# Re-timing the end of the attention pipeline: slots of the last value group and of the last chunk's normalise and split steps

A Trainium2 kernel in raw Bass, reviewed for correctness before it was run.

## The reference

~~~python
import numpy as np
import jax
import jax.numpy as jnp
def _softmax(x, axis=-1):
    return jax.nn.softmax(x, axis=axis)
def _gelu(x):
    return jax.nn.gelu(x, approximate=True)
def _silu(x):
    return jax.nn.silu(x)
def _sigmoid(x):
    return jax.nn.sigmoid(x)
def _layernorm(x, axis=-1, eps=1e-05):
    m = jnp.mean(x, axis=axis, keepdims=True)
    v = jnp.var(x, axis=axis, keepdims=True)
    return (x - m) / jnp.sqrt(v + eps)
def _scatter_add(tgt, idx, src, axis=0):
    return tgt.at[idx].add(src)
def _segment_sum(src, seg, n):
    return jax.ops.segment_sum(src, seg, n)
kernel_name = 'mk_seq_preln_d1_jaxref_r4_fe9ed5'
def setup_inputs(seed: int=0):
    np.random.seed(seed)
    _w = jnp.asarray
    def _L0_attn_setup():
        import jax, jax.numpy as jnp
        import numpy as np
        MODEL_DIM = 256
        NUM_HEADS = 16
        HEAD_DIM = MODEL_DIM // NUM_HEADS
        WINDOW_SIZE = 64
        BATCH = 1
        SEQ_LEN = 1024
        def local_causal_bias(seq_len, window_size, dtype):
            i = jnp.arange(seq_len)[:, None]
            j = jnp.arange(seq_len)[None, :]
            allowed = (j <= i) & (j > i - window_size)
            neg_inf = jnp.array(-jnp.inf, dtype=dtype)
            return jnp.where(allowed, jnp.array(0.0, dtype=dtype), neg_inf)
        key = jax.random.key(seed)
        k_h, k_q, k_k, k_v, k_o = jax.random.split(key, 5)
        s = 1.0 / np.sqrt(MODEL_DIM)
        hidden = jax.random.normal(k_h, (BATCH, SEQ_LEN, MODEL_DIM), dtype=jnp.float32)
        Wq = jax.random.normal(k_q, (MODEL_DIM, MODEL_DIM), dtype=jnp.float32) * s
        Wk = jax.random.normal(k_k, (MODEL_DIM, MODEL_DIM), dtype=jnp.float32) * s
        Wv = jax.random.normal(k_v, (MODEL_DIM, MODEL_DIM), dtype=jnp.float32) * s
        Wo = jax.random.normal(k_o, (MODEL_DIM, MODEL_DIM), dtype=jnp.float32) * s
        return {'hidden': hidden, 'Wq': Wq, 'Wk': Wk, 'Wv': Wv, 'Wo': Wo}
    _L0_attn_in = _L0_attn_setup()
    def _L0_ffn_setup():
        import jax, jax.numpy as jnp
        import numpy as np
        EPS = 1e-05
        def _quantize(W):
            gamma = jnp.mean(jnp.abs(W))
            return jnp.clip(jnp.round(W / (gamma + EPS)), -1.0, 1.0)
        key = jax.random.key(seed)
        k_x, k_w1, k_b1, k_w2, k_b2 = jax.random.split(key, 5)
        n_embd = 256
        d_ff = 4 * n_embd
        B, S = (4, 1024)
        bound1 = 1.0 / np.sqrt(n_embd)
        bound2 = 1.0 / np.sqrt(d_ff)
        x = jax.random.normal(k_x, (B, S, n_embd), dtype=jnp.float32)
        W1 = jax.random.uniform(k_w1, (d_ff, n_embd), jnp.float32, -bound1, bound1)
        b1 = jax.random.uniform(k_b1, (d_ff,), jnp.float32, -bound1, bound1)
        W2 = jax.random.uniform(k_w2, (n_embd, d_ff), jnp.float32, -bound2, bound2)
        b2 = jax.random.uniform(k_b2, (n_embd,), jnp.float32, -bound2, bound2)
        return {'x': x, 'W1': W1, 'b1': b1, 'W2': W2, 'b2': b2}
    _L0_ffn_in = _L0_ffn_setup()
    _d = {'L0_attn_hidden': _L0_attn_in['hidden'], 'L0_attn_Wq': _L0_attn_in['Wq'], 'L0_attn_Wk': _L0_attn_in['Wk'], 'L0_attn_Wv': _L0_attn_in['Wv'], 'L0_attn_Wo': _L0_attn_in['Wo'], 'L0_ffn_W1': _L0_ffn_in['W1'], 'L0_ffn_b1': _L0_ffn_in['b1'], 'L0_ffn_W2': _L0_ffn_in['W2'], 'L0_ffn_b2': _L0_ffn_in['b2']}
    _x0 = _d['L0_attn_hidden']
    _d['L0_attn_hidden'] = jax.random.normal(jax.random.fold_in(jax.random.key(seed), 1), (4, 2048, 256), dtype=_x0.dtype)
    del _x0
    return _d
def reference(L0_attn_hidden, L0_attn_Wq, L0_attn_Wk, L0_attn_Wv, L0_attn_Wo, L0_ffn_W1, L0_ffn_b1, L0_ffn_W2, L0_ffn_b2):
    def _L0_attn_ref(hidden, Wq, Wk, Wv, Wo):
        import jax, jax.numpy as jnp
        import numpy as np
        MODEL_DIM = 256
        NUM_HEADS = 16
        HEAD_DIM = MODEL_DIM // NUM_HEADS
        WINDOW_SIZE = 64
        BATCH = 1
        SEQ_LEN = 1024
        def local_causal_bias(seq_len, window_size, dtype):
            i = jnp.arange(seq_len)[:, None]
            j = jnp.arange(seq_len)[None, :]
            allowed = (j <= i) & (j > i - window_size)
            neg_inf = jnp.array(-jnp.inf, dtype=dtype)
            return jnp.where(allowed, jnp.array(0.0, dtype=dtype), neg_inf)
        B, S, D = hidden.shape
        def proj(x, W):
            y = jnp.einsum('bsd,ed->bse', x, W)
            return y.reshape(B, S, NUM_HEADS, HEAD_DIM).transpose(0, 2, 1, 3)
        q = proj(hidden, Wq)
        k = proj(hidden, Wk)
        v = proj(hidden, Wv)
        scale = 1.0 / np.sqrt(HEAD_DIM)
        bias = local_causal_bias(S, WINDOW_SIZE, hidden.dtype)
        scores = jnp.einsum('bhqd,bhkd->bhqk', q, k) * scale + bias
        attn = jax.nn.softmax(scores, axis=-1)
        out = jnp.einsum('bhqk,bhkd->bhqd', attn, v)
        out = out.transpose(0, 2, 1, 3).reshape(B, S, D)
        return jnp.einsum('bsd,ed->bse', out, Wo)
    def _L0_ffn_ref(x, W1, b1, W2, b2):
        import jax, jax.numpy as jnp
        import numpy as np
        EPS = 1e-05
        def _quantize(W):
            gamma = jnp.mean(jnp.abs(W))
            return jnp.clip(jnp.round(W / (gamma + EPS)), -1.0, 1.0)
        Wq1 = _quantize(W1)
        Wq2 = _quantize(W2)
        h = jax.nn.relu(jnp.einsum('bsd,fd->bsf', x, Wq1) + b1)
        out = jnp.einsum('bsf,df->bsd', h, Wq2) + b2
        return out
    x = L0_attn_hidden
    x = x + _L0_attn_ref(_layernorm(x, axis=-1), L0_attn_Wq, L0_attn_Wk, L0_attn_Wv, L0_attn_Wo)
    x = x + _L0_ffn_ref(_layernorm(x, axis=-1), L0_ffn_W1, L0_ffn_b1, L0_ffn_W2, L0_ffn_b2)
    return x
_drawn_inputs = setup_inputs
def setup_inputs(seed=0):
    import zlib
    import numpy as np
    out = dict(_drawn_inputs(seed))
    spreads = {}
    factors = {'L0_ffn_b1': 22.137, 'L0_ffn_b2': 64.0}
    for name, (base, spread) in spreads.items():
        noise = np.random.default_rng([zlib.crc32(name.encode()), seed]).standard_normal(out[name].shape)
        drawn = base * np.exp(spread * noise) if base else spread * noise
        out[name] = jnp.asarray(drawn.astype(out[name].dtype))
    for name, factor in factors.items():
        out[name] = (out[name] * factor).astype(out[name].dtype)
    return out
~~~

## The kernel before

This version passed the check below.

Parts that the change does not touch are left out, as marked.

~~~python
import concourse.bass as bass
from concourse import mybir
from contextlib import ExitStack
TOK, D, F = 8192, 256, 1024
CH = 512
NCH = TOK // CH
PER_BATCH = 2048 // CH
NQ = NCH * 16
NEG = -1e30
BIG = 61440.0
NX = 6
PARTS = ((0, 0), (1, 0), (0, 1))
WS = 256.0
V_LATE = 10
A_T, A_Q, A_K, A_V = (1, 2), (5, 14), (6, 15), (10, 13)
A_STATS, A_RSTD, A_NORM = (-24, -14), -12, (-7, -6)
N_STATS, N_RSTD, N_NORM = ((-14, 1, 11), (-13, 2, 17)), (-12, 3, 21), ((-5, 7, 23), (-3, 9, 22))
Q_DMA, K_DMA, V_DMA, A_CARRY = (7, 20), (15, 22), 17, 1
C_WO, C_STATS, C_RSTD = (8, 11), (10, 14), (12, 16)
C_T, C_F, C_Y = (12, 17), (14, 20), (18, 25)
E_WO, E_T = (C_WO[0], C_T[0]), (C_T[0], C_Y[0])
OUT_DMA, X_DMA = (23, 29), 36
X_LATE = (8, 17, 25)
PV_LAG, O_ADD, O_SPLIT = 8, 9, 15
R_INV, R_PARK, R_WIDEN, R_MUL = 9, 10, 11, 13
L_MAX, L_EXP, L_TURN, L_PART = 0, 1, 2, 3
N_LATE = 3
NP = 3
V_CLEAR = (15, 18, 22, 26)
W_ABS, W_TERNARY, W_FOLD = (1, 2, 3, 4), (6, 8, 10, 12, 14, 16, 18, 20), (15, 16, 17, 18, 19, 20)
SLOTS = range(-44, NQ + 48)
def chunk_at(n, pos, first):
    c, r = divmod(n - pos, 16)
    c += first
    return c if r == 0 and 0 <= c < NCH else None
def stage_a(n, pos):
    return chunk_at(n, pos, 1)
def norm_at(n, pos, front):
    c = stage_a(n, pos)
    return 1 + front.index(n) if n in front else c if c == 0 or c and c > len(front) else None
def v_at(n, t):
    c = stage_a(n, A_V[t])
    return c if t else 1 if n == V_LATE else None if c == 1 else c
def spread(n, pos, soonest):
    c = stage_a(n, pos)
    return 0 if n == soonest - 16 else c or None
def stage_c(n, pos, end=None):
    c = chunk_at(n, pos, -1)
    if end in (None, pos):
        return c
    return NCH - 1 if chunk_at(n, end, -1) == NCH - 1 else None if c == NCH - 1 else c
def pair_at(n, lag):
    h, r = divmod(n - lag, 8)
    return divmod(h, 2) if r == 0 and 0 <= h < 2 * NCH else None
def group_at(n, lag):
    g, r = divmod(n - lag, 4)
    return g if r == 0 and 0 <= g < 4 * NCH else None
def values_at(n, lag):
    return 0 if n == lag + 2 else group_at(n, lag) or None
def _turns():
    pos = {("C", "wo0"): C_WO[0], ("C", "wo1"): C_WO[1]}
    for h in range(2):
        pos["C", f"t{h}"] = C_T[h]
        pos["C", f"y{h}"] = C_Y[h]
        for f in range(4):
            pos["C", f"f{h}{f}"] = C_F[h] + f
    for i, p in enumerate((A_T[0], A_T[1], A_Q[0], A_K[0], A_V[0], A_V[1], A_Q[1], A_K[1])):
        pos["A", i] = p
    late = {("C", NCH - 1, "wo1"): E_WO[1] + 0.5, ("C", NCH - 1, "t1"): E_T[1] - 0.5}
    order = [(V_LATE if (stage, c, name) == ("A", 1, 4) else 16 * (c + (1 if stage == "C" else -1)) + late.get((stage, c, name), p), stage == "A", i, stage, c, name)
             for c in range(NCH) for i, ((stage, name), p) in enumerate(pos.items())]
    turn, holder, nxt = {}, {}, 0
    for slot, _, _, stage, c, name in sorted(order):
        nxt = nxt + 1 if slot >= W_FOLD[5] + 2 else (nxt + 1) % 2
        bank = 4 + nxt % 4
        if stage == "A" and c == 0 and 2 <= name < 6:
            bank = name - 2
        turn[stage, c, name] = bank, holder.get(bank)
        holder[bank] = stage, c, name
    names = [key[1:] for key in turn if key[0] == "C"]
    split = [key for key in names if key[1][0] in "tf"]
    return turn, {key: i for i, key in enumerate(names)}, {key: i for i, key in enumerate(split)}
TURN, USE, SPLIT = _turns()
def build(nc, x_d, wq_d, wk_d, wv_d, wo_d, w1_d, b1_d, w2_d, b2_d, identf_d, maskf_d, smask_d, kmask_d, out_d):
    f32, f16, b16 = mybir.dt.float32, mybir.dt.float16, mybir.dt.bfloat16
    ALU, ACT, AX = mybir.AluOpType, mybir.ActivationFunctionType, mybir.AxisListType
    x_t = x_d.rearrange("b s d -> (b s) d").rearrange("(c t p) d -> c p t d", p=128, t=4)
    out_t = out_d.rearrange("b s d -> (b s) d").rearrange("(c t p) d -> c p t d", p=128, t=4)
    with ExitStack() as ctx:
        def sb(name, shape, dt):
            return ctx.enter_context(nc.sbuf_tensor(name, shape, dt))
        def sem(name):
            return ctx.enter_context(nc.semaphore(name))
        identf = sb("identf", [128, 128], f32)
        identb = sb("identb", [128, 128], b16)
        maskf = sb("maskf", [128, 384], b16)
        mhalf = sb("mhalf", [128, 4], f32)
        onesf = sb("onesf", [128, 128], f32)
        ones = sb("ones", [128, 256], f16)
        wT = {n: [sb(f"w{n}{p}", [128, 2, 256], f16) for p in "hl"] for n in "qkvo"}
        w1T = sb("w1T", [128, 2, F], f16)
        w1L = sb("w1L", [128, F], f16)
        w2T = sb("w2T", [128, 8, D], f16)
        fold = [sb(f"fold{i}", [128, 128], f16) for i in range(4)]
        identh = sb("identh", [128, 128], f16)
        bp = sb("bp", [128, F + D], f16)
        xs = [sb(f"x{i}", [128, 4, D], f32) for i in range(NX)]
        xnA = sb("xnA", [128, 4, D], f32)
        xnC = sb("xnC", [128, 2, D], f32)
        xTA = [sb(f"xTA{p}", [128, 2, 512], f16) for p in "hl"]
        xTC = [sb(f"xTC{p}", [128, 2, 256], f16) for p in "hl"]
        stA = sb("stA", [128, 4, 6], f32)
        stC = sb("stC", [128, 2, 6], f32)
        mvA = sb("mvA", [128, 4, 3], f32)
        mvC = sb("mvC", [128, 2, 3], f32)
        veA = sb("veA", [128, 4], f32)
        veC = sb("veC", [128, 2], f32)
        meanA = sb("meanA", [128, 4], f32)
        meanC = sb("meanC", [128, 2], f32)
        shiftA = [sb(f"shiftA{i}", [128, 4], f32) for i in range(2)]
        shiftC = [sb(f"shiftC{i}", [128, 2], f32) for i in range(2)]
# ... lines 122 to 148 left out
        parked = [nc.dram_tensor(f"parked{t}", (2, 128, 32), f32, kind="Internal").ap() for t in range(2)]
        banks = [ctx.enter_context(nc.psum_tensor(f"ps{i}", [128, 512], f32)) for i in range(8)]
# ... lines 151 to 183 left out
        def by_four(bank):
            return bank[:, :].rearrange("p (b q) -> p q b", b=4)
        def a_bank(c, w):
            return banks[TURN["A", c, w - 8 * c][0]]
        def c_bank(c, name):
            return banks[TURN["C", c, name][0]]
        def place_k(e, c, t, groups=(0, 1)):
            e.wait_ge(s_alo, 8 * c + 4 + 4 * t)
# ... lines 192 to 209 left out
        def place_q(e, c, t, heads=((0, 1, 2, 3), (0, 1, 2, 3), (0, 1, 2, 3))):
# ... lines 211 to 214 left out
            for (to, v), hs in zip(((qbd[t], 0), (qm, 0), (qbd[t], 1)), heads):
                if to is qm and t == 1:
                    continue
                if to is qm and c == 0:
                    e.wait_ge(s_zm, 1)
                e.wait_ge((s_ahi, s_alo)[v], 8 * c + 3 + 4 * t)
# ... lines 221 to 224 left out
        NQD, NKD = (12, 8), (2, 1)
        block = ctx.enter_context(nc.Block())
        @block.sync
        def _(e):
# ... lines 229 to 254 left out
            for n in SLOTS:
                for t in range(2):
                    c = spread(n, Q_DMA[t], A_Q[t] + 2)
                    if c is not None:
                        place_q(e, c, t, ((0, 1, 2, 3), (0, 1, 2, 3), (0, 1, 2, 3) if c or t else (2, 3)))
                    c = spread(n, K_DMA[t], A_K[t] + 2)
                    if c is not None:
                        place_k(e, c, t, (0, 1) if c or t else (1,))
                c = spread(n, V_DMA, 17)
                if c is not None:
# ... lines 265 to 267 left out
        def _(e):
# ... lines 269 to 309 left out
                e.tensor_tensor(rstdC[m][:, :], veC[:, :], mhalf[:, 0:2], ALU.pow).then_inc(s_powC, 1)
                e.wait_ge(s_powC, h + 1)
                e.tensor_tensor(shiftC[m][:, :], meanC[:, :], rstdC[m][:, :], ALU.mult).then_inc(s_rsC, 1)
            def o_norm(c, t):
                e.wait_ge(d_r[t], 16 * (c + 1))
                e.wait_ge(s_osum, 4 * c + 2 * t + 2)
                e.tensor_tensor(osum[:, t, :], osum[:, t, :], rwide[t][:, :], ALU.mult).then_inc(s_on, 1)
            def o_split(c, t):
                e.wait_ge(s_on, 2 * c + t + 1)
                if c >= 1:
                    e.wait_ge(s_c, USE[c - 1, "wo1"] + 1)
                e.tensor_copy(oT[0][:, t, :], osum[:, t, :]).then_inc(s_oh, 1)
                e.wait_ge(s_oh, 2 * c + t + 1)
                e.tensor_tensor(oT[1][:, t, :], osum[:, t, :], oT[0][:, t, :], ALU.subtract).then_inc(s_ol, 1)
            def c_norm(c, u):
                h = 2 * c + u
                e.wait_ge(s_rsC, h + 1)
                if h >= 1:
                    e.wait_ge(s_c, USE[(h - 1) // 2, f"t{(h - 1) % 2}"] + 1)
                for t in range(2):
                    ins = e.tensor_scalar(xnC[:, t, 0:D - 1], xs[c % NX][:, 2 * u + t, 0:D - 1], rstdC[u][:, t:t + 1],
                                          shiftC[u][:, t:t + 1], ALU.mult, ALU.add)
                ins.then_inc(s_xnC, 1)
            def low(n):
                g = n // 4
                o = slice(384 * (n % 4), 384 * (n % 4) + 384)
                e.wait_ge(s_tr, n + 1)
                if g >= 2:
                    e.wait_ge(s_pv, g - 1)
                e.tensor_copy(th[g % 2][:, o], pt[n % 3][:, :]).then_inc(s_hp, 1)
                e.wait_ge(s_hp, n + 1)
                e.tensor_tensor(tl[g % 2][:, o], pt[n % 3][:, :], th[g % 2][:, o], ALU.subtract).then_inc(s_lo, 1)
            for n in SLOTS:
                if n == SLOTS[0]:
                    clear_keys_and_queries()
                    e.wait_ge(s_const, 1)
                if n == -16:
                    e.wait_ge(s_xnA, 2)
                    mask_queries()
                    for m in range(4):
                        clear_values(0, m)
                    biases()
                if n == -9:
                    for m in range(4):
                        clear_values(1, m)
                for h in range(2):
                    c = stage_c(n, C_RSTD[h])
                    if c is not None:
                        rstd_c(2 * c + h)
                        c_norm(c, h)
                c = norm_at(n, A_RSTD, N_RSTD)
                if c is not None:
                    rstd_a(c)
                c = stage_a(n, A_CARRY)
                if c is not None and c >= 1:
                    carry(c)
                if n in V_CLEAR:
                    m = V_CLEAR.index(n)
                    e.wait_ge(s_td, 4 if m < 2 else 8)
                    clear_values(2, m)
                if 0 <= n - L_PART < NQ - N_LATE:
                    low(n - L_PART)
                ct = pair_at(n, R_MUL)
                if ct is not None and ct != (NCH - 1, 1):
                    o_norm(*ct)
                ct = pair_at(n, O_SPLIT)
                if ct is not None and ct != (NCH - 1, 1):
                    o_split(*ct)
        @block.scalar
        def _(e):
            def park_r(c, t):
                e.wait_ge(s_rt, 2 * c + t + 1)
                if c >= 1:
                    e.wait_ge(d_r[t], 16 * c)
                e.dma_start(parked[t].rearrange("g p q -> p g q"), rturn[t][:, :, :]).then_inc(d_p[t], 16)
            def widen_r(c, t):
                e.wait_ge(d_p[t], 16 * (c + 1))
                if c >= 1:
                    e.wait_ge(s_on, 2 * (c - 1) + t + 1)
                e.dma_start(rwide[t][:, :], bass.AP(tensor=parked[t].tensor, offset=0, ap=[[1024, 8], [0, 16], [1, 512]])
                            ).then_inc(d_r[t], 16)
            def store(c, u):
                e.wait_ge(s_cdv, USE[c, f"y{u}"] + 1)
                e.dma_start(out_t[c][:, 2 * u:2 * u + 2, :], xs[c % NX][:, 2 * u:2 * u + 2, :]).then_inc(d_out[c % 2], 16)
            def load_x(c):
                e.dma_start(xs[c % NX][:, :, :], x_t[c]).then_inc(d_x[c % NX], 16)
            def mask_keys():
                e.wait_ge(d_km, 16)
                for g in range(2):
                    e.activation(kw[g][:, :, :], kmask.unsqueeze(1).to_broadcast([128, 16, 96]), ACT.Copy).then_inc(s_kw, 1)
            def masks():
                e.wait_ge(d_id, 16)
                e.activation(identb[:, :], identf[:, :], ACT.Copy)
                e.wait_ge(d_m, 16)
                e.activation(maskf[:, :], pr[1][:, :], ACT.Copy).then_inc(s_mask, 1)
            def weights(ws):
                for w in ws:
                    n, t = "qkvo"[w // 2], w % 2
                    e.wait_ge(s_wp, w + 1)
                    hi, src = wT[n][0][:, t, :], banks[4 + w % 4][:, 0:256]
                    if n == "v":
                        hi, src = hi.rearrange("p (a g) -> p g a", g=4), src.rearrange("p (g a) -> p g a", g=4)
                    e.activation(hi, src, ACT.Copy,
                                 scale=WS * (0.25 if n == "q" else 1.0)).then_inc(s_whi, 1)
            def magnitudes(j):
                e.wait_ge(d_w["1" if j < 2 else "2"], 16)
                if j == 0:
                    e.wait_ge(s_bias, 1)
                w = (n1 if j < 2 else n2).rearrange("p a b -> p (a b)")[:, 1024 * (j % 2):1024 * (j % 2) + 1024]
                e.activation(junk[j], w, ACT.Abs, accum_out=gpart[:, j // 2, j % 2:j % 2 + 1]).then_inc(s_abs, 1)
            def fold_w1(j):
                cols = slice(512 * (j % 2), 512 * (j % 2) + 512)
                dst = (w1T[:, 0, cols], w1L[:, cols], w1T[:, 1, cols])[j // 2]
                e.wait_ge(s_fp, j + 1)
                e.activation(dst, cbank[0][:, :], ACT.Copy).then_inc(s_fe, 1)
            def exps(n):
                p, m, bank = pr[n % NP], negm[n % 4], sbank[n % 3]
                r = rsum[n // 8 % 2][:, n // 4 % 2, n % 4, :]
                e.wait_ge(s_mx, n + 1)
                if n >= NP:
                    e.wait_ge(s_tr, n - NP + 1)
                if n >= 16:
                    e.wait_ge(s_rd, n // 8 - 1)
                for u in range(4):
                    ins = e.activation(p[:, 96 * u:96 * u + 96], bank[:, 96 * u:96 * u + 96], ACT.Exp,
                                       bias=m[:, u:u + 1], accum_out=r[:, u:u + 1])
                ins.then_inc(s_ex, 1)
            def a_norm(c, u):
# ... lines 438 to 462 left out
            def a_v(c, u):
# ... lines 464 to 467 left out
                e.activation(vd[:, 2 * u:2 * u + 2, 0].rearrange("p t h d g -> p t (h d g)"),
                             a_bank(c, w)[:, :].rearrange("p (a b) -> p a b", b=256), ACT.Copy, scale=1 / WS).then_inc(s_ahi, 1)
            def o_copy(gg):
                e.wait_ge(s_pv, gg + 1)
                e.activation(ohalf[:, :], pvbank[0:64, :], ACT.Copy).then_inc(s_oc, 1)
            def c_t(c, h):
                e.wait_ge(s_c, USE[c, f"t{h}"] + 1)
                e.activation(xTC[0][:, :, :].rearrange("p a b -> p (a b)"), c_bank(c, f"t{h}")[:, :],
                             ACT.Copy).then_inc(s_chi, 1)
            def c_f(c, h, f):
                e.wait_ge(s_c, USE[c, f"f{h}{f}"] + 1)
                e.activation(hT[0][:, 2 * f:2 * f + 2, :].rearrange("p a b -> p (a b)"), c_bank(c, f"f{h}{f}")[:, :],
                             ACT.Relu).then_inc(s_chi, 1)
            def late_high(n):
                o = slice(384 * (n % 4), 384 * (n % 4) + 384)
                e.wait_ge(s_tr, n + 1)
                e.wait_ge(s_pv, n // 4 - 1)
                e.activation(th[n // 4 % 2][:, o], pt[n % 3][:, :], ACT.Copy).then_inc(s_ht, 1)
            def o_high(c, t):
                e.wait_ge(s_on, 2 * c + t + 1)
                e.wait_ge(s_c, USE[c - 1, "wo1"] + 1)
                e.activation(oT[0][:, t, :], osum[:, t, :], ACT.Copy).then_inc(s_oh, 1)
            for n in SLOTS:
                if n == SLOTS[0]:
                    e.dma_start(xs[0][:, 2:4, :], x_t[0][:, 2:4, :]).then_inc(d_xb, 16)
                    load_x(1)
                    e.dma_start(nat["o"], wo_d.rearrange("(t p) d -> p t d", p=128)).then_inc(d_w["o"], 16)
                    mask_keys()
                if n == -16:
                    weights(range(6))
                    e.wait_ge(s_wlo, 4)
                    load_x(2)
                    masks()
                if n == -12:
                    weights(range(6, 8))
                if n == A_K[0] + 2 - 16:
                    place_q(e, 0, 0, ((), (), (0, 1)))
                    place_k(e, 0, 0, (0,))
                if n in X_LATE:
                    e.wait_ge(s_wlo, 8)
                    load_x(3 + X_LATE.index(n))
                if n in W_ABS:
                    magnitudes(W_ABS.index(n))
                for j in range(6):
                    if n - 1 == W_FOLD[j]:
                        fold_w1(j)
                c = stage_c(n, X_DMA)
                if c is not None and c + NX < NCH:
                    e.wait_ge(d_out[c % 2], 32 * (c // 2 + 1))
                    load_x(c + NX)
                for u in range(2):
                    c = stage_c(n, OUT_DMA[u])
                    if c is not None:
                        store(c, u)
                ct = pair_at(n, R_PARK)
                if ct is not None:
                    park_r(*ct)
                ct = pair_at(n, R_WIDEN)
                if ct is not None:
                    widen_r(*ct)
                gg = values_at(n, PV_LAG + 1)
                if gg is not None:
                    o_copy(gg)
                ct = pair_at(n, O_SPLIT)
                if ct is not None and ct == (NCH - 1, 1):
                    o_high(*ct)
                for h in range(2):
                    c = stage_c(n, C_T[h] + 1, E_T[h] + 1)
                    if c is not None:
                        c_t(c, h)
                    for f in range(4):
                        c = stage_c(n, C_F[h] + f + 1)
                        if c is not None:
                            c_f(c, h, f)
                for t in range(2):
                    c = stage_a(n, A_T[t] + 1)
                    if c is not None:
                        a_t(c, t)
                    c = stage_a(n, A_Q[t] + 1)
                    if c is not None:
                        a_q(c, t)
                    c = stage_a(n, A_K[t] + 1)
                    if c is not None:
                        a_k(c, t)
                    c = v_at(n - 1, t)
                    if c is not None:
                        a_v(c, t)
                if 0 <= n - L_EXP < NQ:
                    exps(n - L_EXP)
                if NQ - N_LATE <= n - L_PART < NQ:
                    late_high(n - L_PART)
                for u in range(2):
                    c = norm_at(n, A_NORM[u], N_NORM[u])
                    if c is not None and (c, u) != (0, 1):
                        a_norm(c, u)
            e.wait_ge(d_out[0], 32 * NCH // 2)
            e.wait_ge(d_out[1], 32 * NCH // 2)
        @block.vector
        def _(e):
            def consts():
                e.memset(mhalf[:, :], -0.5).then_inc(s_const, 1)
                e.memset(mvA[:, :, 2:3], 1e-5)
                e.memset(onesf[:, :], 1.0)
                e.memset(ones[:, :], 1.0).then_inc(s_const, 1)
                e.memset(mvC[:, :, 2:3], 1e-5)
                for t in range(2):
                    e.memset(rden[t][:, :, 16:32], 0.0)
            def fold_consts():
                e.wait_ge(d_id, 16)
                last = identf[:, 127:128].to_broadcast([128, 128])
                e.tensor_scalar(fold[0][:, :], last, -1.0, None, ALU.mult)
                e.tensor_tensor(fold[1][:, :], identf[:, :], last, ALU.subtract)
                e.tensor_copy(identh[:, :], identf[:, :])
                e.memset(fold[2][:, :], 0.0)
                e.memset(fold[3][:, :], 0.0)
                e.memset(xnC[:, :, D - 1:D], 1.0 + 2.0 ** -12).then_inc(s_fc, 1)
                e.wait_ge(s_fc, 1)
                e.memset(fold[2][0:1, 127:128], 1.0)
                e.memset(fold[3][32:33, 127:128], 4096.0).then_inc(s_fc, 1)
            def weights(ws):
                for w in ws:
                    n, t, bank = "qkvo"[w // 2], w % 2, banks[4 + w % 4]
                    hi, lo, src = wT[n][0][:, t, :], wT[n][1][:, t, :], bank[:, 0:256]
                    if n == "v":
                        hi, lo = (z.rearrange("p (a g) -> p g a", g=4) for z in (hi, lo))
                        src = src.rearrange("p (g a) -> p g a", g=4)
# ... lines 594 to 649 left out
            def a_stats(c, u):
                e.wait_ge(d_x[c % NX], 16 * (c // NX + 1))
                if c == 0 and u:
                    e.wait_ge(d_xb, 16)
                for t in (2 * u, 2 * u + 1):
# ... lines 655 to 682 left out
            def a_v(c, u):
# ... lines 684 to 686 left out
                e.scalar_tensor_tensor(out=lo, in0=a_bank(c, w)[:, :].rearrange("p (a b) -> p a b", b=256),
                                       scalar=1 / WS, in1=hi, op0=ALU.mult, op1=ALU.subtract).then_inc(s_alo, 1)
            def o_add(gg):
                c, g = gg // 4, gg % 4
                e.wait_ge(s_oc, gg + 1)
                if c >= 1:
                    e.wait_ge(s_ol, 2 * (c - 1) + g // 2 + 1)
# ... lines 694 to 699 left out
            def late_low(n):
                o = slice(384 * (n % 4), 384 * (n % 4) + 384)
                e.wait_ge(s_ht, n - NQ + N_LATE + 1)
                e.tensor_tensor(tl[n // 4 % 2][:, o], pt[n % 3][:, :], th[n // 4 % 2][:, o], ALU.subtract).then_inc(s_lt, 1)
            def o_low(c, t):
                e.wait_ge(s_oh, 2 * c + t + 1)
                e.tensor_tensor(oT[1][:, t, :], osum[:, t, :], oT[0][:, t, :], ALU.subtract).then_inc(s_ol, 1)
            def residual(c, u, name):
                x2 = xs[c % NX][:, 2 * u:2 * u + 2, :].rearrange("p a b -> p (a b)")
                e.wait_ge(s_c, USE[c, name] + 1)
                e.scalar_tensor_tensor(out=x2, in0=c_bank(c, name)[:, :], scalar=1 / WS if name[0] == "w" else 1.0,
                                       in1=x2, op0=ALU.mult, op1=ALU.add).then_inc(s_cdv, 1)
            def c_stats(c, u):
                h = 2 * c + u
                e.wait_ge(s_cdv, USE[c, f"wo{u}"] + 1)
                for t in range(2):
                    e.bn_stats(stC[:, t, :], xs[c % NX][:, 2 * u + t, :]).then_inc(s_stC, 1)
                e.wait_ge(s_stC, 2 * h + 2)
                if h >= 1:
                    e.wait_ge(s_rsC, h)
                for t in range(2):
                    ins = e.bn_aggr(mvC[:, t, 0:2], stC[:, t, :])
                ins.then_inc(s_agC, 1)
                e.wait_ge(s_agC, h + 1)
                e.tensor_reduce(meanC[:, :], mvC[:, :, 0:1], AX.X, ALU.max, negate=True)
                e.tensor_reduce(veC[:, :], mvC[:, :, 1:3], AX.X, ALU.add).then_inc(s_mvC, 1)
            def c_t(c, h):
                e.wait_ge(s_chi, SPLIT[c, f"t{h}"] + 1)
                e.tensor_tensor(xTC[1][:, :, :].rearrange("p a b -> p (a b)"), c_bank(c, f"t{h}")[:, :],
                                xTC[0][:, :, :].rearrange("p a b -> p (a b)"),
                                ALU.subtract).then_inc(s_cdv, 1)
            def c_f(c, h, f):
                hi, lo = (hT[p][:, 2 * f:2 * f + 2, :].rearrange("p a b -> p (a b)") for p in range(2))
                e.wait_ge(s_chi, SPLIT[c, f"f{h}{f}"] + 1)
                e.scalar_tensor_tensor(out=lo, in0=c_bank(c, f"f{h}{f}")[:, :], scalar=0.0, in1=hi,
                                       op0=ALU.max, op1=ALU.subtract).then_inc(s_cdv, 1)
            for n in SLOTS:
                if n == SLOTS[0]:
                    consts()
                if n == -16:
                    weights(range(6))
                if n == -12:
                    weights(range(6, 8))
                if n == -8:
                    fold_consts()
                    bias_low()
                if n == W_TERNARY[0] - 2:
                    sums()
                if n == W_TERNARY[0]:
                    thresholds()
                if n - 1 in W_TERNARY:
                    ternary(W_TERNARY.index(n - 1))
                ct = pair_at(n, R_INV)
                if ct is not None:
                    inverse(*ct)
                if 0 <= n - L_TURN < NQ:
                    turn(n - L_TURN)
                if ct is not None:
                    turn_inverse(*ct)
                gg = values_at(n, O_ADD)
                if gg is not None:
                    o_add(gg)
                ct = pair_at(n, R_MUL)
                if ct is not None and ct == (NCH - 1, 1):
                    o_norm(*ct)
                ct = pair_at(n, O_SPLIT)
                if ct is not None and ct == (NCH - 1, 1):
                    o_low(*ct)
                if 0 <= n - L_MAX < NQ:
                    biggest(n - L_MAX)
                if NQ - N_LATE <= n - L_PART < NQ:
                    late_low(n - L_PART)
                for u in range(2):
                    c = stage_c(n, C_WO[u] + 1, E_WO[u] + 1)
                    if c is not None:
                        residual(c, u, f"wo{u}")
                    c = stage_c(n, C_T[u] + 1, E_T[u] + 1)
                    if c is not None:
                        c_t(c, u)
                    for f in range(4):
                        c = stage_c(n, C_F[u] + f + 1)
                        if c is not None:
                            c_f(c, u, f)
                    c = stage_c(n, C_Y[u] + 2)
                    if c is not None:
                        residual(c, u, f"y{u}")
                for t in range(2):
                    c = stage_a(n, A_T[t] + 1)
                    if c is not None:
                        a_t(c, t)
                    c = stage_a(n, A_Q[t] + 1)
                    if c is not None:
                        a_q(c, t)
                    c = stage_a(n, A_K[t] + 1)
                    if c is not None:
                        a_k(c, t)
                    c = v_at(n - 1, t)
                    if c is not None:
                        a_v(c, t)
                if n == A_NORM[0] - 16:
                    first_norm()
                for u in range(2):
                    c = norm_at(n, A_STATS[u], N_STATS[u])
                    if c is not None:
                        a_stats(c, u)
                        if u:
                            a_aggr(c)
                    c = stage_c(n, C_STATS[u])
                    if c is not None:
                        c_stats(c, u)
        @block.tensor
        def _(e):
            def weights(ws):
                for w in ws:
                    n, t, bank = "qkvo"[w // 2], w % 2, banks[4 + w % 4]
                    e.wait_ge(d_w[n], 32 if n == "q" else 16)
                    if w >= 4:
                        e.wait_ge(s_wlo, w - 3)
                    for c in range(2):
                        ins = e.transpose(bank[:, c * 128:(c + 1) * 128], nat[n][:, c, t * 128:(t + 1) * 128],
                                          identf[:, :])
                    ins.then_inc(s_wp, 1)
            def mean():
                e.wait_ge(s_gs, 1)
                e.matmul(cbank[0][:, 0:2], onesf[:, 0:128], gsum[:, :], start=True, stop=True).then_inc(s_gt, 1)
            def ternary(j):
                bank = cbank[(j + 1) % 2 if j < 4 else 1]
                if j == 0:
# ... lines 828 to 857 left out
            def scores(n):
                c, g, iq = n // 16, n // 4 % 4, n % 4
                bank = sbank[n % 3]
                first = c % PER_BATCH == 0 and iq == 0
                if n >= 3:
                    e.wait_ge(s_ex, n - 2)
# ... lines 864 to 875 left out
                for u in range(4):
                    blk = 4 * iq + u
                    for m in range(2):
                        to = qm if g < 2 and m else qbd[g // 2]
                        keys = kw[g][:, blk, :] if g < 2 and m else ks[g][:, m, 32 * blk:32 * blk + 96]
                        ins = e.matmul(bank[:, 96 * u:96 * u + 96], to[:, g % 2, blk % 4, :, blk // 4], keys,
                                       start=(g < 2 and not first and m == 0 and u == 0),
                                       stop=(m == 1 and u == 3), skip_group_check=True)
                ins.then_inc(s_sc, 1)
            def values(gg):
                c, g = gg // 4, gg % 4
                e.wait_ge(s_lo, min(4 * gg + 4, NQ - N_LATE))
                if 4 * gg + 4 == NQ:
                    e.wait_ge(s_lt, N_LATE)
                e.wait_ge(d_v[c % 3], 256 * (c // 3 + 1))
                if gg >= 1:
                    e.wait_ge(s_osum, gg)
                else:
                    e.wait_ge(s_alo, 6)
                k0 = 0 if c % PER_BATCH == 0 else -2
                for k in range(k0, 16):
# ... lines 897 to 899 left out
                    for tt in (th, tl):
                        rhs = tt[gg % 2][:, off:off + 64 * num].rearrange("p (a b) -> p a b", b=64)[:, :, 0:32]
                        ins = e.matmul(pvbank[:, 32 * i0:32 * i1], lhs, rhs, start=(k == k0 and tt is th),
                                       stop=(k == 15), skip_group_check=True)
                ins.then_inc(s_pv, 1)
            def free(stage, c, name):
                bank, held = TURN[stage, c, name]
                if held is None and bank < 4:
                    return banks[bank]
                if held is None and bank < 6:
                    e.wait_ge(s_wlo, 6)
                elif held is None:
# ... lines 912 to 915 left out
                else:
                    e.wait_ge(s_cdv, USE[held[1:]] + 1)
                return banks[bank]
            def a_t(c, k):
                bank = free("A", c, k)
                for t in range(4):
                    if t % 2 == 0:
                        e.wait_ge(s_xnA, 2 * c + 1 + t // 2)
                        if c == 0 and t == 2:
                            e.wait_ge(s_xn0, 1)
                    ins = e.transpose(bank[:, 128 * t:128 * t + 128], xnA[:, t, k * 128:(k + 1) * 128], identf[:, :])
# ... lines 927 to 971 left out
            def c_f(c, h, f):
# ... lines 973 to 976 left out
                for j in range(2):
                    ff, o = slice((2 * f + j) * 128, (2 * f + j + 1) * 128), slice(j * 256, j * 256 + 256)
                    for xp in range(2):
                        if xp:
                            e.wait_ge(s_cdv, USE[c, f"t{h}"] + 1)
                        for k in range(2):
                            w = w1L[:, ff] if xp and k else w1T[:, k, ff]
                            ins = e.matmul(bank[:, o], w, xTC[xp][:, k, :], start=(xp + k == 0),
                                           stop=(xp + k == 2))
                ins.then_inc(s_c, 1)
            def c_y(c, h, t):
# ... lines 988 to 990 left out
                for hp, done, count in ((0, s_chi, SPLIT), (1, s_cdv, USE)):
                    for f in range(8):
                        if f % 2 == 0:
                            e.wait_ge(done, count[c, f"f{h}{f // 2}"] + 1)
                        ins = e.matmul(bank[:, o], hT[hp][:, f, t * 128:(t + 1) * 128], w2T[:, f, :],
                                       start=False, stop=(f == 7 and hp == 1))
                if t:
                    ins.then_inc(s_c, 1)
# ... lines 999 to 1004 left out
            for n in SLOTS:
# ... lines 1006 to 1019 left out
                if 0 <= n < NQ:
                    scores(n)
                gg = values_at(n, PV_LAG)
                if gg is not None:
                    values(gg)
                for h in range(2):
                    c = stage_c(n, C_WO[h], E_WO[h])
# ... lines 1027 to 1052 left out
_INS = ["L0_attn_hidden", "L0_attn_Wq", "L0_attn_Wk", "L0_attn_Wv", "L0_attn_Wo",
        "L0_ffn_W1", "L0_ffn_b1", "L0_ffn_W2", "L0_ffn_b2"]
def _constants():
# ... lines 1056 to 1068 left out
    smask = np.repeat(smask, 4, axis=1)
    return {"identf": np.eye(128, dtype=np.float32), "maskf": maskf, "smask": smask, "kmask": kmask}
def kernel(**inputs):
    import numpy as np
# ... lines 1073 to 1076 left out
    for name, a in [(n, inputs[n]) for n in _INS] + list(_constants().items()):
        a = np.ascontiguousarray(a)
        arrays[f"in_{name}"] = a
        args.append(nc.dram_tensor(f"in_{name}", a.shape, mybir.dt.from_np(a.dtype), kind="ExternalInput").ap())
    out = nc.dram_tensor("out", (4, 2048, 256), mybir.dt.float32, kind="ExternalOutput").ap()
    build(nc, *args, out)
    r = run_bass_kernel_spmd(nc, [arrays], core_ids=[0])
    return r.results[0]["out"]
~~~

## The change

The tail of the kernel waits on the last attention group before the final output projection and FFN can begin. The change issues the last `values` matmuls, with their copy and add, two slots earlier. It moves the last normalise and split forward to follow them. It also puts the split of the last chunk's first half behind the previous chunk's LayerNorm work on GpSimd, so that work is not delayed. New helpers `split_at` and `mul_at`, plus a special case in `values_at`, hold the exceptional slots; every other chunk keeps its schedule.

~~~diff
--- before.py
+++ after.py
@@ -24,8 +24,9 @@
 PV_LAG, O_ADD, O_SPLIT = 8, 9, 15
 R_INV, R_PARK, R_WIDEN, R_MUL = 9, 10, 11, 13
 L_MAX, L_EXP, L_TURN, L_PART = 0, 1, 2, 3
 N_LATE = 3
+E_VALUES, E_MUL, E_SPLIT = 2, 12, (18, 13)
 NP = 3
 V_CLEAR = (15, 18, 22, 26)
 W_ABS, W_TERNARY, W_FOLD = (1, 2, 3, 4), (6, 8, 10, 12, 14, 16, 18, 20), (15, 16, 17, 18, 19, 20)
 SLOTS = range(-44, NQ + 48)
@@ -54,10 +55,26 @@
     return divmod(h, 2) if r == 0 and 0 <= h < 2 * NCH else None
 def group_at(n, lag):
     g, r = divmod(n - lag, 4)
     return g if r == 0 and 0 <= g < 4 * NCH else None
+def split_at(n):
+    if n == 16 * NCH - 16 + E_SPLIT[0]:
+        return NCH - 1, 0
+    if n == 16 * NCH - 8 + E_SPLIT[1]:
+        return NCH - 1, 1
+    ct = pair_at(n, O_SPLIT)
+    return None if ct and ct[0] == NCH - 1 else ct
+def mul_at(n):
+    if n == 16 * NCH - 8 + E_MUL:
+        return NCH - 1, 1
+    ct = pair_at(n, R_MUL)
+    return None if ct == (NCH - 1, 1) else ct
 def values_at(n, lag):
-    return 0 if n == lag + 2 else group_at(n, lag) or None
+    last = 4 * NCH - 1
+    if n == 4 * last + lag - E_VALUES:
+        return last
+    gg = group_at(n, lag) or None
+    return 0 if n == lag + 2 else None if gg == last else gg
 def _turns():
     pos = {("C", "wo0"): C_WO[0], ("C", "wo1"): C_WO[1]}
     for h in range(2):
         pos["C", f"t{h}"] = C_T[h]
@@ -368,12 +385,12 @@
                     e.wait_ge(s_td, 4 if m < 2 else 8)
                     clear_values(2, m)
                 if 0 <= n - L_PART < NQ - N_LATE:
                     low(n - L_PART)
-                ct = pair_at(n, R_MUL)
+                ct = mul_at(n)
                 if ct is not None and ct != (NCH - 1, 1):
                     o_norm(*ct)
-                ct = pair_at(n, O_SPLIT)
+                ct = split_at(n)
                 if ct is not None and ct != (NCH - 1, 1):
                     o_split(*ct)
         @block.scalar
         def _(e):
@@ -527,9 +544,9 @@
                     widen_r(*ct)
                 gg = values_at(n, PV_LAG + 1)
                 if gg is not None:
                     o_copy(gg)
-                ct = pair_at(n, O_SPLIT)
+                ct = split_at(n)
                 if ct is not None and ct == (NCH - 1, 1):
                     o_high(*ct)
                 for h in range(2):
                     c = stage_c(n, C_T[h] + 1, E_T[h] + 1)
@@ -758,12 +775,12 @@
                     turn_inverse(*ct)
                 gg = values_at(n, O_ADD)
                 if gg is not None:
                     o_add(gg)
-                ct = pair_at(n, R_MUL)
+                ct = mul_at(n)
                 if ct is not None and ct == (NCH - 1, 1):
                     o_norm(*ct)
-                ct = pair_at(n, O_SPLIT)
+                ct = split_at(n)
                 if ct is not None and ct == (NCH - 1, 1):
                     o_low(*ct)
                 if 0 <= n - L_MAX < NQ:
                     biggest(n - L_MAX)
~~~

## The check

The check is the build for the chip, then a run in the instruction-level simulator with its race detector on. The run must end, and the outputs must be finite and agree with the reference within bounds. The ways it can end:

A. it passes
B. a data race: two accesses to the same memory (SBUF, PSUM or DRAM) that nothing orders, a PSUM bank conflict among them
C. a semaphore race: a wait that different increments can meet, or an increment or clear that is not ordered with a wait and can change what the wait sees
D. deadlock or hang: instructions wait on each other for ever, whether the build finds the cycle, the simulator stops, or the run times out
E. NaN or inf turns up in an output or on the way
F. wrong values: finite, but they differ from the reference by more than the check allows
G. a read of memory that was never written or still holds another tile's data, or an access out of bounds
H. the build refuses the kernel: no space, an operand or instruction that the hardware rules do not allow, or a check of the builder such as low-precision accumulation
I. the chip stops the program with an error

## The review, before the run

**Slots, with NCH = 16 and NQ = 256.**
- `values(63)` moves from PE slot 260 to 258; `o_copy(63)` and `o_add(63)` move from 261 to 259.
- `o_norm(15,1)` on Vector moves from 261 to 260; `o_high`/`o_low(15,1)` move from 263 to 261.
- `o_split(15,0)` on GpSimd moves from 255 to 258.
- The old slots return None, so no call is lost or doubled.

**Deadlock: none found.**
- `values(63)` waits for `s_lt` = 3, from `late_low(255)` in Vector slot 258. That needs `late_high(255)` in Scalar slot 258, which needs `turn(255)` in Vector slot 257 and `s_pv` >= 62.
- Earlier Scalar work in slot 258 needs nothing later than slot 257.
- `s_osum` >= 63 comes from `o_add(62)` in Vector slot 257, fed by PE slot 256.
- `o_norm(15,1)` at 260 follows `o_add(63)` at 259 and `widen_r` at Scalar slot 259.

**Buffers: safe where visible.**
- `ohalf` and `pvbank`: `values(63)` waits for `s_osum` >= 63, so `o_add(62)` has finished reading.
- `th[1]`/`tl[1]`: `late_high` waits for `s_pv` >= 62, so `values(61)` is done.
- `osum`: `o_add(63)` needs `s_ol` >= 30. By its wait index `g//2`, it belongs to half 1, while the delayed split reads half 0.
- `oT`: `o_split` and `o_high` wait for `USE[14,"wo1"] + 1`, and `o_low` waits for `s_oh` >= 32.
- Shapes, dtypes and arithmetic do not change.

**`s_on`, shared by GpSimd and Vector: ordered.** `o_norm(15,0)` is in GpSimd slot 253, before `low(252)` in slot 255. `values(63)` waits for `s_lo` >= 253, and Vector's `o_norm(15,1)` follows from it. Increment 31 therefore precedes increment 32.

**`s_oh`, shared by GpSimd and Scalar: the place of least trust.** `o_split(15,0)` issues `e.tensor_copy(oT[0][:, t, :], ...).then_inc(s_oh, 1)` and then `e.wait_ge(s_oh, 2 * c + t + 1)`, which is >= 31. Scalar's `o_high(15,1)` increments the same semaphore. The wait at 31 is sound only if GpSimd's increment must precede Scalar's.

Before the change an indirect chain ensured this:
1. `o_split(15,0)` sat in GpSimd slot 255, ahead of `c_norm(14,1)` in slot 256.
2. PE's t1 transpose of chunk 14, in slot 257, needs that normalised data.
3. `values(63)` followed on PE in slot 260, then `o_copy`, `o_add`, `o_norm(15,1)` and, through `s_on` >= 32, `o_high(15,1)`.

Now the split is in GpSimd slot 258, after `c_norm(14,1)`. GpSimd's next work is chunk 15's `rstd_c` in slot 268, too late to order anything.

`o_high(15,1)` waits only for `s_on` >= 32 and `s_c` for chunk 14's wo1. The first reaches back to `o_norm(15,0)` and `low(252)`, both ahead of the moved split. The second comes from PE slot 251. `o_add(63)` asks only for `s_ol` >= 30. No visible wait on this path needs `s_oh` or `s_ol` at 31.

With `s_oh` at 30, Scalar may raise it to 31 while GpSimd's copy is unfinished. The GpSimd wait then passes on the wrong increment, and the subtract may read `oT[0][:, 0, :]` too early. Program order on GpSimd is no substitute for that wait. A three-slot gap in the nominal schedule is not an ordering.

`s_ol` has the same weakness. Vector's `o_low(15,1)` waits for `s_oh` >= 32, which covers GpSimd's copy but not its subtract. Increments 31 and 32 of `s_ol` are unordered, and any PE wait at 31 would be ambiguous. The late `low` work has separate `s_ht` and `s_lt`; the split has no such separation.

The values would probably be right under the simulator's actual timing. The fault is a missing order, which a race detector should report.

Chances: A 0.17, B 0.06, C 0.71, D 0.03, E 0.005, F 0.01, G 0.005, H 0.005, I 0.005.

Forecast: C.

## The result

The version failed with a semaphore race.

~~~text
SemaphoreRace: Activation (I-6228) increments semaphore 179:s_oh from 31 to 32 and is not ordered after Pool (I-3149)'s wait for it >= 31, which can be met by Pool (I-3147) (incremented it to 31) and also by this update: on hardware the wait may pass after either.
~~~

## The repair

A later version passed the same check. Against the failing version:

~~~diff
--- before.py
+++ after.py
@@ -19,19 +19,19 @@
 C_WO, C_STATS, C_RSTD = (8, 11), (10, 14), (12, 16)
 C_T, C_F, C_Y = (12, 17), (14, 20), (18, 25)
 E_WO, E_T = (C_WO[0], C_T[0]), (C_T[0], C_Y[0])
 OUT_DMA, X_DMA = (23, 29), 36
 X_LATE = (8, 17, 25)
 PV_LAG, O_ADD, O_SPLIT = 8, 9, 15
 R_INV, R_PARK, R_WIDEN, R_MUL = 9, 10, 11, 13
 L_MAX, L_EXP, L_TURN, L_PART = 0, 1, 2, 3
 N_LATE = 3
-E_VALUES, E_MUL, E_SPLIT = 2, 12, (18, 13)
+E_VALUES, E_MUL, E_SPLIT = 0, 13, (18, 14)
 NP = 3
 V_CLEAR = (15, 18, 22, 26)
 W_ABS, W_TERNARY, W_FOLD = (1, 2, 3, 4), (6, 8, 10, 12, 14, 16, 18, 20), (15, 16, 17, 18, 19, 20)
 SLOTS = range(-44, NQ + 48)
 def chunk_at(n, pos, first):
     c, r = divmod(n - pos, 16)
     c += first
     return c if r == 0 and 0 <= c < NCH else None
 def stage_a(n, pos):
@@ -497,19 +497,19 @@
                              ACT.Relu).then_inc(s_chi, 1)
             def late_high(n):
                 o = slice(384 * (n % 4), 384 * (n % 4) + 384)
                 e.wait_ge(s_tr, n + 1)
                 e.wait_ge(s_pv, n // 4 - 1)
                 e.activation(th[n // 4 % 2][:, o], pt[n % 3][:, :], ACT.Copy).then_inc(s_ht, 1)
             def o_high(c, t):
                 e.wait_ge(s_on, 2 * c + t + 1)
                 e.wait_ge(s_c, USE[c - 1, "wo1"] + 1)
-                e.activation(oT[0][:, t, :], osum[:, t, :], ACT.Copy).then_inc(s_oh, 1)
+                e.activation(oT[0][:, t, :], osum[:, t, :], ACT.Copy).then_inc(s_ht, 1)
             for n in SLOTS:
                 if n == SLOTS[0]:
                     e.dma_start(xs[0][:, 2:4, :], x_t[0][:, 2:4, :]).then_inc(d_xb, 16)
                     load_x(1)
                     e.dma_start(nat["o"], wo_d.rearrange("(t p) d -> p t d", p=128)).then_inc(d_w["o"], 16)
                     mask_keys()
                 if n == -16:
                     weights(range(6))
                     e.wait_ge(s_wlo, 4)
@@ -713,19 +713,19 @@
             def o_norm(c, t):
                 e.wait_ge(d_r[t], 16 * (c + 1))
                 e.wait_ge(s_osum, 4 * c + 2 * t + 2)
                 e.tensor_tensor(osum[:, t, :], osum[:, t, :], rwide[t][:, :], ALU.mult).then_inc(s_on, 1)
             def late_low(n):
                 o = slice(384 * (n % 4), 384 * (n % 4) + 384)
                 e.wait_ge(s_ht, n - NQ + N_LATE + 1)
                 e.tensor_tensor(tl[n // 4 % 2][:, o], pt[n % 3][:, :], th[n // 4 % 2][:, o], ALU.subtract).then_inc(s_lt, 1)
             def o_low(c, t):
-                e.wait_ge(s_oh, 2 * c + t + 1)
+                e.wait_ge(s_ht, N_LATE + 1)
                 e.tensor_tensor(oT[1][:, t, :], osum[:, t, :], oT[0][:, t, :], ALU.subtract).then_inc(s_ol, 1)
             def residual(c, u, name):
                 x2 = xs[c % NX][:, 2 * u:2 * u + 2, :].rearrange("p a b -> p (a b)")
                 e.wait_ge(s_c, USE[c, name] + 1)
                 e.scalar_tensor_tensor(out=x2, in0=c_bank(c, name)[:, :], scalar=1 / WS if name[0] == "w" else 1.0,
                                        in1=x2, op0=ALU.mult, op1=ALU.add).then_inc(s_cdv, 1)
             def c_stats(c, u):
                 h = 2 * c + u
                 e.wait_ge(s_cdv, USE[c, f"wo{u}"] + 1)
~~~

## Which parts matter

Each of these was run through the same check:

- only the part of the repair at lines 28 to 28 (from `E_VALUES, E_MUL, E_SPLIT = 2, 12, (18, 13)`) of the failing version: failed with a semaphore race, as before
- only the part of the repair at lines 506 to 506 (from `e.activation(oT[0][:, t, :], osum[:, t, :], ACT.Copy).then_inc(s_oh, 1`) of the failing version: deadlocked ("DeadlockException: Deadlock detected! / simulate(): machine quiescent with 13 timeline(s) still parked — deadlock: /   core 0 I-19834: parked on SemWait { wait: SyncWait { sync_type: semaphore, id: 145, ant_name: Some("s_cdv"), wait_mode: sem_ge_imm, wait_value: Some(206), wait_reg: None }, receive_overhead_ns: 12 }")
- only the part of the repair at lines 722 to 722 (from `e.wait_ge(s_oh, 2 * c + t + 1)`) of the failing version: failed with a semaphore race, as before
- the repair without its part at lines 28 to 28 (from `E_VALUES, E_MUL, E_SPLIT = 2, 12, (18, 13)`) of the failing version: passed the check
- the repair without its part at lines 506 to 506 (from `e.activation(oT[0][:, t, :], osum[:, t, :], ACT.Copy).then_inc(s_oh, 1`) of the failing version: failed with a semaphore race, as before
- the repair without its part at lines 722 to 722 (from `e.wait_ge(s_oh, 2 * c + t + 1)`) of the failing version: deadlocked ("DeadlockException: Deadlock detected! / simulate(): machine quiescent with 47 timeline(s) still parked — deadlock: /   core 0 I-19835: parked on DeviceAcquire { device: Engine { engine: PE, component: WAIT_STAGE }, role: OTHER, parts: DeviceParts { mask: 65535, mode: 0 } }")

## Why

**The fault.** The semaphore `s_oh` has two writers for chunk 15. GpSimd's `o_split(15,0)` does this:

- `e.tensor_copy(oT[0][:, t, :], osum[:, t, :]).then_inc(s_oh, 1)`, which takes `s_oh` from 30 to 31;
- `e.wait_ge(s_oh, 2 * c + t + 1)`, which is 2·15 + 0 + 1 = 31, before the subtract that reads the copy.

Scalar's `o_high(15,1)` also ends in `.then_inc(s_oh, 1)`. If it lands first, it is the increment to 31, and GpSimd's wait passes on it. In the reported run Pool made 31 and Activation made 32. The checker objects because nothing forces that order.

**What the change removed.** `pair_at(n, O_SPLIT)` put `o_split(15,0)` in GpSimd slot 255. `E_SPLIT[0]` = 18 puts it in slot 16·16 − 16 + 18 = 258. GpSimd's `c_norm(14,1)` is in slot 256, so the split used to precede it and now follows it. Before, the chain was: split, `c_norm(14,1)`, PE's t1 transpose of chunk 14 (slot 257), `values(63)` later on PE, `o_copy(63)`, `o_add(63)`, `o_norm(15,1)` with `s_osum` >= 64, then `o_high(15,1)` with `s_on` >= 32. The transpose's own wait is among the lines left out. GpSimd's next listed work after slot 258 is `rstd_c` for chunk 15 in slot 268, too late to order anything. `o_high`'s two waits, on `s_on` and `s_c`, do not reach back to the moved copy.

**The repair.** Lines 506 and 722 are the cure, and only together. `o_high` now raises `s_ht`, and `o_low` waits for `s_ht` >= `N_LATE + 1` = 4. In the printed code Scalar alone raises `s_ht`: three times in `late_high`, then once here. `s_oh` is left to GpSimd alone, so its wait for 31 can be met only by its own copy. This removes the ambiguity itself. The missing order between the two halves is no longer needed by that wait.

- The repair without line 28 passed, so the timing constants are not needed.
- Line 28 alone still raced. It moves `values(63)` back to slot 260 and `o_high` to 262, but keeps `E_SPLIT[0]` = 18.
- Line 722 alone, and the repair without 506, still raced: Scalar still raises `s_oh`.
- Line 506 alone deadlocked. `s_oh` stops at 31 while `o_low(15,1)` waits for 32. That wait stands in Vector slot 261, ahead of `c_f(14,1,0)` in the same slot. Sorting `_turns` by slot gives `USE[14,"f10"]` = 205, so that `c_f` is the increment of `s_cdv` to 206. The printed instruction is parked on exactly 206. Its engine is not printed.
- The repair without 722 deadlocked. `o_low` again waits for an `s_oh` of 32 that never comes. The printed line shows a PE instruction parked; the link from Vector to it is inferred.

**Not settled.** No run put back only `E_SPLIT[0]` to slot 255, so that the broken chain is the whole cause rests on the code (not run). `s_ol` still has increments from both GpSimd and Vector in the passing version. The PE waits on it are left out, so why it is accepted is not shown; a wait for the full 32 could not pass before both increments had landed.

## On a chip

The missing order is in the code, so nothing shown on a chip would supply it, and the wait could pass on Scalar's increment if Scalar overtook GpSimd. Actual harm is not shown: Scalar must first overtake a copy placed three slots earlier, and the Trainium skill's page "GPSIMD Engine Reference" says each core works through its own partitions in turn, while this copy and subtract cover the same partitions. That page does not settle whether the subtract would then read old bytes.

## The review in hindsight

The review chose the right letter and named the reported pair of instructions. The step that decided it was counting `o_split`'s wait as 31, seeing that `o_high` raises the same semaphore, and then tracing the old order through `c_norm(14,1)` in slot 256. It showed that a split in slot 258 falls behind that link. It also said that the values would probably be right under the simulator's timing; in the reported run GpSimd did reach 31 first.

One claim went too far: "`s_ol` has the same weakness." The repair leaves both `s_ol` increments shared and passes. For harm there must be a wait at 31 that either increment can meet, and no such wait on `s_ol` is printed. The review did make a later clause conditional ("any PE wait at 31 would be ambiguous"), but the heading statement was not. The printed `o_add(63)` wait is for 30, and `o_low(15,1)` follows it on Vector, so that wait is not exposed.

## What to carry to other kernels

When work is moved to another slot in a hand-synchronised kernel, list every semaphore that the moved code raises or waits on and that another engine also raises. For each wait, show that it cannot pass on an increment other than the one it is meant for; an order that came through unrelated work on the same queue can disappear when the work moves past it. The cure that passed here gave each of the two copies a semaphore raised by one engine, changing the increment and its wait together: either one alone still failed, by race or by deadlock. The shift of slots at line 28 alone did not cure it.
